# A change to a kernel

A Trainium2 kernel in raw Bass. Each change is traced through the code before it is run; then its result is given, and at the end why.

## The inputs

The reference program's inputs, by name, type and shape:

~~~text
x: float32 [16, 512, 512]
ctx_1024: float32 [16, 512, 512]
mask_Bx1xSxS2_fk1: float32 [16, 1, 512, 512]
L0_xattn_Wq: float32 [512, 1024]
L0_xattn_bq: float32 [1024]
L0_xattn_Wk: float32 [512, 1024]
L0_xattn_bk: float32 [1024]
L0_xattn_Wv: float32 [512, 1024]
L0_xattn_bv: float32 [1024]
L0_xattn_Wo: float32 [1024, 512]
L0_xattn_bo: float32 [512]
L0_xattn_gamma: float32 [512]
L0_xattn_beta: float32 [512]
~~~

## The kernel

This version passes the check below. Parts that the changes do not touch are left out, as marked.

~~~python
from contextlib import ExitStack
import concourse.bass as bass
from concourse import mybir
F32 = mybir.dt.float32
F16 = mybir.dt.float16
ALU = mybir.AluOpType
ACT = mybir.ActivationFunctionType
AXIS = mybir.AxisListType
P = 128
B, S, D = 16, 512, 512
H, DH = 16, 64
WIDTH = H * DH
PAIRS = H // 2
GROUP = 4
GW = GROUP * P
QT, KT, DT = S // P, S // P, D // P
TILES = 2 * QT
E_TILES = 8
POOL_TILES = (7,)
VECTOR_TILES = tuple(i for i in range(TILES) if i not in POOL_TILES)
SCORE_SCALE = 1.0 / 8.0
# ... lines 22 to 25 left out
DMA = 16
# ... lines 27 to 36 left out
def cross_attention(nc, x, xt, ct, mask, wq, bq, wk, bk, wv, bv, wo, bo, gamma, beta, out):
    ctx = ExitStack()
    with ctx:
# ... lines 40 to 45 left out
        def aligned_base():
            return -(-nc.sbuf_base // 32) * 32
        def stage(name, shape, at):
            return nc.alloc_sbuf_tensor_at(name, shape, F32, offset=at)
# ... lines 50 to 52 left out
        p16 = sb("p16", [P, QT, 2, 2, S], F16)
        pT_at = aligned_base()
        pT = sb("pT", [P, 2, QT, 2, 2, KT, P], F16)
# ... lines 56 to 63 stand in the diff
        xc16 = {t: sb(f"{t}T16", [P, DT, 2, S], F16) for t in "xc"}
# ... lines 65 to 71 stand in the diff
        row_max, neg_max = sb("row_max", [P, 2, TILES]), sb("neg_max", [P, 2, TILES])
        row_sum, inv_sum = sb("row_sum", [P, 2, TILES]), sb("inv_sum", [P, 2, TILES])
# ... lines 74 to 83 left out
        w_max = {w: cols(PAIRS if w == "o" else DT) for w in "qkvo"}
        w_bound = {w: cols(DT) for w in "qkv"}
        b_max = {n: cols(2) for n in "qk"}
        w_total = {w: cols(2) for w in "qkvo"}
        w_scale = {w: cols(1) for w in "qkvo"}
        part, bound, scale = cols(3), cols(3), cols(3)
        product = [cols(DT) for _ in range(3)]
        qk_back, score_scale, v_scale, vo_back, undo = (cols(1) for _ in range(5))
        score_ps = ps("score_ps", [P, 4, S])
        ctx_ps = ps("ctx_ps", [P, S])
        fill_ps = ps("fill_ps", [P, FILL_BANKS, S])
        bias_in = sem("bias_in")
        rows_in = sem("rows_in")
        consts_set = sem("consts_set")
        w_in = {w: [sem(f"w{w}_in{i}") for i in range(4)] for w in "qkvo"}
        w_max_taken = {w: sem(f"w{w}_max_taken") for w in "qkvo"}
        w_summed = {w: sem(f"w{w}_summed") for w in "qkvo"}
        w_scale_step = {w: sem(f"w{w}_scale_step") for w in "qkvo"}
# ... lines 102 to 104 left out
        w_split = {w: sem(f"w{w}_split") for w in "qkvo"}
        qk_back_ready = sem("qk_back_ready")
        vo_back_ready = sem("vo_back_ready")
        bias_out_ready = sem("bias_out_ready")
        bo_ready = sem("bo_ready")
# ... lines 110 to 114 left out
        xc_max_taken = {t: sem(f"{t}_max_taken") for t in "xc"}
        bound_multiplied = sem("bound_multiplied")
        bound_summed = sem("bound_summed")
        bound_ready = sem("bound_ready")
        scale_ready = sem("scale_ready")
# ... lines 120 to 123 left out
        xc_rounded = {t: sem(f"{t}T_rounded") for t in "xc"}
        xc_scaled = {t: sem(f"{t}T_scaled") for t in "xc"}
        xc_split = {t: sem(f"{t}T_split") for t in "xc"}
        qk_ready = {w: sem(f"{w}_ready") for w in "QK"}
        qk_rounded = {w: sem(f"{w}_rounded") for w in "QK"}
        qk_split = {w: sem(f"{w}_split") for w in "QK"}
# ... lines 130 to 143 left out
        ctx_split = sem("ctx_split")
        out_ready = sem("out_ready")
# ... lines 146 to 156 left out
        def is_first(n):
            return isinstance(n, int) and n == 0
# ... lines 159 to 166 left out
        def out_no(n, q):
            return n * QT + q + 1
# ... lines 169 to 172 left out
        def split_done(n, p, i):
            eng, tiles = ("gpsimd", POOL_TILES) if i in POOL_TILES else ("vector", VECTOR_TILES)
            return p_split[eng], (n * PAIRS + p) * len(tiles) + tiles.index(i) + 1
        def fill_read(n, kind, k):
            if kind in "QK":
                return qk_split[kind], pair_no(n, k)
            if kind == "V":
                return v_split, n * 2 * KT + k + 1
# ... lines 181 to 193 stand in the diff
            body(B - 2, B - 1, None, False)
            body(B - 1, None, None, False)
        block = ctx.enter_context(nc.Block())
        @block.sync
        def _(sp):
            def load_input(n, t, tiles, early=False):
                if is_first(n) and not early:
                    return
                for i in tiles:
                    if i == 0 and not is_first(n):
                        sp.wait_ge(xc_split[t], n * DT)
                    sp.dma_start(raw_input(t, i), (xt if t == "x" else ct)[n, i * P:(i + 1) * P, :]).then_inc(
                        xc_in[DT * "xc".index(t) + i], DMA)
            def load_weight(w):
                src = {"q": wq, "k": wk, "v": wv, "o": wo}[w].rearrange("(j p) n -> p j n", p=P)
# ... lines 209 to 215 stand in the diff
                for q in tiles:
                    if not is_first(n):
                        sp.wait_ge(masked, tile_no(n - 1, PAIRS - 1, 2 * q + 1))
# ... lines 219 to 225 stand in the diff
                for q in tiles:
                    sp.wait_ge(normed, out_no(n, q))
                    sp.dma_start(out[n, q * P:(q + 1) * P, :], acc[:, q, :]).then_inc(stored[q], DMA)
            def transpose_probs(n, p, queries):
                par = p % 2
                for q in queries:
                    if q == 0 and not (is_first(n) and p < 2):
                        sp.wait_ge(pv_ready, n * PAIRS + p - 1)
                    if q == 0 and is_first(n) and p == 1:
                        sp.wait_ge(w_split["v"], PAIRS)
                    if 2 * q + 1 in POOL_TILES:
                        sp.wait_ge(*split_done(n, p, 2 * q))
                    sp.wait_ge(*split_done(n, p, 2 * q + 1))
# ... lines 239 to 241 left out
                    ).then_inc(pT_in[par][q], DMA)
            def start():
                load_input(0, "x", range(DT), early=True)
                load_weight("q")
                load_input(0, "c", range(DT), early=True)
                load_weight("k")
                load_mask(0, range(QT), early=True)
                load_weight("v")
# ... lines 250 to 259 stand in the diff
                    load_input(nxt, "c", range(0, 1))
                if here is not None:
# ... lines 262 to 308 left out
                    transpose_probs(nxt, 0, range(0, 1))
                if prev is not None:
# ... lines 311 to 317 stand in the diff
        def _(pe):
            def sum_weight_rows(w):
# ... lines 320 to 325 stand in the diff
            def sum_first_bound(c):
                pe.wait_ge(bound_multiplied, c + 1)
                nc.tensor.matmul(ctx_ps[:, BOUND_COL + c:BOUND_COL + c + 1], ones[:, :].to_broadcast([P, P]), part[:, c:c + 1], start=True,
# ... lines 329 to 338 stand in the diff
                if is_first(n):
                    return
                pe.wait_ge(bound_multiplied, 3 * n + 3)
                pe.wait_ge(ctx_split, (n - 1) * PAIRS + 3)
                nc.tensor.matmul(ctx_ps[:, BOUND_COL:BOUND_COL + 3], ones[:, :].to_broadcast([P, P]), part, start=True, stop=True).then_inc(
# ... lines 344 to 349 left out
            def fill(n, kind, k):
                bank_no = FILL_BANK[f"{kind}{k}"]
# ... lines 352 to 361 stand in the diff
                    if kind in "QK":
                        w, t = ("q", "x") if kind == "Q" else ("k", "c")
                        if k == 0:
                            pe.wait_ge(xc_split[t], n * DT + j + 1)
                        cut = slice(k * P, (k + 1) * P)
                        lhs, rhs = [w16[w][:, j, l, cut] for l in (0, 1)], [xc16[t][:, j, l, :] for l in (0, 1)]
                    elif kind == "V":
                        if k == 0:
                            pe.wait_ge(xc_split["c"], n * DT + j + 1)
# ... lines 371 to 377 left out
                    mm = products(bank, lhs, rhs, j == 0, j == parts - 1)
                mm.then_inc({"Q": qk_ready["Q"], "K": qk_ready["K"], "V": v_ready, "O": out_ready}[kind], 1)
                users[bank_no] = fill_read(n, kind, k)
            def scores(n, p, queries):
                par = p % 2
                halves = (slice(0, DH), slice(DH, P))
                for q in queries:
# ... lines 385 to 389 left out
                    for lq, lk in ((0, 0), (1, 0), (0, 1)):
                        for a in range(2):
# ... lines 392 to 395 left out
                            mm = nc.tensor.matmul(banks[a], qk16["q"][halves[a], par, lq, cut],
                                                  qk16["k"][halves[a], par, lk, :], start=lq == lk, stop=lk == 1)
                            if lk == 1:
                                mm.then_inc(s_ready, 1)
            def values(n, p):
                par, g = p % 2, p // GROUP
# ... lines 402 to 410 stand in the diff
                    if p % GROUP == 0:
                        pe.wait_ge(v_split, n * 2 * KT + g * KT + t + 1)
                    for plane, piece in ((0, 0), (0, 1), (1, 0)):
                        for a in range(2):
                            col = (2 * (p % GROUP) + a) * DH
                            mm = nc.tensor.matmul(ctx_ps[a * DH:(a + 1) * DH, :], v16[:, g, t, piece, col:col + DH],
# ... lines 417 to 429 stand in the diff
                if here is not None:
                    fill(here, "K", 3)
                    fill(here, "V", 3)
# ... lines 433 to 445 left out
                if here is not None:
                    scores(here, 4, range(0, 2))
                if prev is not None:
# ... lines 449 to 457 stand in the diff
                    values(here, 2)
                    fill(here, "Q", 6)
                    scores(here, 5, range(2, 4))
# ... lines 461 to 477 left out
                if nxt is not None:
                    fill(nxt, "Q", 1)
                if here is not None:
                    values(here, 5)
# ... lines 482 to 490 stand in the diff
                    scores(nxt, 0, range(0, 2))
                    fill(nxt, "K", 1)
                    fill(nxt, "V", 2)
# ... lines 494 to 502 left out
                if nxt is not None:
                    scores(nxt, 1, range(2, 4))
                if here is not None:
# ... lines 506 to 520 stand in the diff
                if is_first(n) and not early:
                    return
                c = "xc".index(t)
                for i in tiles:
                    if i == 0:
                        act.wait_ge(scale_ready, c + 1 if is_first(n) else bound_no(n))
                        if not is_first(n):
                            act.wait_ge(qk_ready["QK"[c]], n * PAIRS)
                            if t == "c":
                                act.wait_ge(v_ready, n * 2 * KT)
                    nc.scalar.activation(xc16[t][:, i, 0, :], raw_input(t, i), ACT.Copy,
                                         scale=scale[:, c:c + 1]).then_inc(xc_rounded[t], 1)
# ... lines 533 to 551 left out
            def exponentials(n, p, tiles):
                for i in tiles:
                    if i % 2 == 0:
                        act.wait_ge(max_negated, query_no(n, p, i // 2))
                    if is_first(n) and p == 0 and i == 0:
                        act.wait_ge(w_split["q"], PAIRS)
                    if not (is_first(n) and p == 0 and i < E_TILES):
                        at_pair, tile = (p, i - E_TILES) if i >= E_TILES else (p - 1, i - E_TILES + TILES)
                        act.wait_ge(*split_done(n, at_pair, tile))
                    nc.scalar.activation(probs[:, i % E_TILES, :], score_ps[:, i % 4, :], ACT.Exp,
                                         bias=neg_max[:, p % 2, i:i + 1],
                                         accum_out=row_sum[:, p % 2, i:i + 1]).then_inc(exp_done, 1)
            def round_probs(n, p, tiles):
                for i in tiles:
                    q, a = i // 2, i % 2
                    if a == 0:
                        if is_first(n) and p == 0 and i == 0:
                            act.wait_ge(w_split["k"], PAIRS)
# ... lines 570 to 572 left out
                            act.wait_ge(sum_inverted, group_no(n, p, i // 4))
                    nc.scalar.activation(p16[:, q, a, 0, :], probs[:, i % E_TILES, :], ACT.Copy,
# ... lines 575 to 585 stand in the diff
                    if q == 0:
# ... lines 587 to 602 stand in the diff
                    evacuate(here, "V", 3)
                    exponentials(here, 2, range(1, 3))
                    round_probs(here, 1, range(6, 8))
# ... lines 606 to 621 left out
                    round_probs(here, 3, range(5, 8))
                    exponentials(here, 4, range(1, 4))
                    round_context(here, 1)
# ... lines 625 to 630 stand in the diff
                    standardize(prev, range(0, 1))
                if here is not None:
                    evacuate(here, "V", 5)
# ... lines 634 to 693 left out
                if nxt is not None:
                    evacuate(nxt, "K", 0)
                if here is not None:
# ... lines 697 to 704 stand in the diff
                    standardize(prev, range(3, 4))
                if here is not None:
                    round_probs(here, 7, range(3, 8))
# ... lines 708 to 723 left out
                if nxt is not None:
                    evacuate(nxt, "K", 2)
# ... lines 726 to 734 stand in the diff
                each = 2 if w == "o" else 1
# ... lines 736 to 742 stand in the diff
                n = PAIRS if w == "o" else DT
                nc.vector.tensor_reduce(w_total[w][:, 0:1], ctx_ps[:, W_COL[w]:W_COL[w] + n], AXIS.X, ALU.add).then_inc(
                    w_scale_step[w], 1)
                dve.wait_ge(w_scale_step[w], 1)
                nc.vector.tensor_scalar(w_total[w][:, 1:2], w_total[w][:, 0:1], 1.0 / (W_ROWS[w] * W_ROW[w]), FLOOR, ALU.mult,
                                        ALU.max).then_inc(w_scale_step[w], 1)
                dve.wait_ge(w_scale_step[w], 2)
                nc.vector.reciprocal(w_scale[w], w_total[w][:, 1:2]).then_inc(w_scale_ready[w], 1)
                dve.wait_ge(w_scale_ready[w], 1)
            def weight_bound(w):
                nc.vector.tensor_scalar(w_bound[w], w_max[w], w_scale[w], 1.0, ALU.mult, ALU.max).then_inc(
                    w_bound_ready[w], 1)
                dve.wait_ge(w_bound_ready[w], 1)
                if w == "v":
                    nc.vector.tensor_scalar(w_bound[w], w_bound[w], QK_CAP / V_CAP, 1.0, ALU.mult, ALU.mult).then_inc(
                        w_bound_ready[w], 1)
                    dve.wait_ge(w_bound_ready[w], 2)
                else:
                    if w == "q":
                        dve.wait_ge(bias_in, 3 * DMA)
                    nc.vector.tensor_reduce(b_max[w][:, 0:1], bias_col[w][:, :], AXIS.X, ALU.max,
                                            apply_absolute_value=True).then_inc(w_bound_ready[w], 1)
                    dve.wait_ge(w_bound_ready[w], 2)
# ... lines 766 to 773 stand in the diff
                                                   op1=ALU.subtract).then_inc(w_split[w], 1)
            def multiply_bound(c):
                t, w = "xcc"[c], "qkv"[c]
# ... lines 777 to 782 stand in the diff
                                        FLOOR, ALU.mult, ALU.max).then_inc(bound_ready, 1)
                dve.wait_ge(bound_ready, done)
                nc.vector.reciprocal(scale[:, cut], bound[:, cut]).then_inc(scale_ready, 1)
            def input_maximum(n, t, tiles, early=False):
                if is_first(n) and not early:
                    return
                c = "xc".index(t)
                for i in tiles:
                    if i == 0 and not is_first(n):
                        dve.wait_ge(bound_multiplied, 3 * n)
                    dve.wait_ge(xc_in[DT * c + i], (n + 1) * DMA)
                    nc.vector.tensor_reduce(xc_max[t][:, i:i + 1], raw_input(t, i), AXIS.X, ALU.max,
                                            apply_absolute_value=True).then_inc(xc_max_taken[t], 1)
# ... lines 796 to 813 left out
            def scale_back_scores(n):
                dve.wait_ge(bound_ready, 2 if is_first(n) else bound_no(n))
                if is_first(n):
                    dve.wait_ge(qk_back_ready, 1)
                else:
                    dve.wait_ge(masked, n * PAIRS * TILES)
                nc.vector.tensor_scalar(score_scale, bound[:, 0:1], bound[:, 1:2], qk_back, ALU.mult, ALU.mult).then_inc(
                    score_scale_ready, 1)
            def value_scale(n, early=False):
                if is_first(n) and not early:
                    return
                dve.wait_ge(scale_ready, bound_no(n))
                if not is_first(n):
                    dve.wait_ge(v_split, n * 2 * KT)
                nc.vector.tensor_scalar(v_scale, bound[:, 1:2], scale[:, 2:3], 1.0, ALU.mult, ALU.mult).then_inc(
                    v_scale_ready, 1)
# ... lines 830 to 836 left out
            def mask_and_max(n, p, tiles):
                for i in tiles:
# ... lines 839 to 844 left out
                    nc.vector.tensor_tensor_reduce(
                        out=score_ps[:, i % 4, :], in0=score_ps[:, i % 4, :], in1=mask_sb[:, q, :],
                        scale=score_scale, scalar=-3.0e38, op0=ALU.mult, op1=ALU.max,
                        accum_out=row_max[:, p % 2, i:i + 1]).then_inc(masked, 1)
            def invert_sums(n, p, j):
                dve.wait_ge(sum_scaled, group_no(n, p, j))
                cut = slice(4 * j, 4 * j + 4)
                nc.vector.reciprocal(inv_sum[:, p % 2, cut], down_sum[:, p % 2, cut]).then_inc(sum_inverted, 1)
            def split_probs(n, p, tiles):
                for i in tiles:
                    q, a = i // 2, i % 2
                    dve.wait_ge(p_rounded, tile_no(n, p, i))
                    nc.vector.scalar_tensor_tensor(
                        out=p16[:, q, a, 1, :], in0=probs[:, i % E_TILES, :], scalar=inv_sum[:, p % 2, i:i + 1],
                        in1=p16[:, q, a, 0, :], op0=ALU.mult, op1=ALU.subtract).then_inc(p_split["vector"], 1)
# ... lines 860 to 864 left out
            def evacuate(n, kind, k):
# ... lines 866 to 872 left out
                elif kind == "V":
                    dve.wait_ge(v_rounded, n * 2 * KT + k + 1)
                    half = k // KT
# ... lines 876 to 885 left out
            def take_stats(n, tiles):
                for q in tiles:
                    dve.wait_ge(acc_added, out_no(n, q))
                    nc.vector.bn_stats(stats[:, q, :], acc[:, q, :]).then_inc(stats_done, 1)
            def take_moments(n):
                for q in range(QT):
                    dve.wait_ge(stats_done, out_no(n, q))
                    nc.vector.bn_aggr(moments[:, q, :], stats[:, q, :]).then_inc(moments_done, 1)
            def add_bias_output():
# ... lines 895 to 914 stand in the diff
                    split_probs(here, 1, range(5, 6))
                if nxt is not None:
# ... lines 917 to 922 stand in the diff
                    take_stats(prev, range(0, 1))
# ... lines 924 to 964 left out
                if prev is not None:
# ... lines 966 to 971 stand in the diff
                if here is not None:
                    mask_and_max(here, 4, range(4, 8))
# ... lines 974 to 980 left out
                    take_moments(prev)
# ... lines 982 to 994 stand in the diff
                    mask_and_max(here, 5, range(4, 7))
# ... lines 996 to 1034 left out
                if nxt is not None:
# ... lines 1036 to 1038 left out
                    scale_back_scores(nxt)
                if here is not None:
# ... lines 1041 to 1054 stand in the diff
                if here is not None:
                    split_probs(here, 7, range(3, 7))
# ... lines 1057 to 1080 left out
                if nxt is not None:
# ... lines 1082 to 1084 left out
                    split_probs(nxt, 1, range(1, 3))
                    invert_sums(nxt, 1, 1)
# ... lines 1087 to 1100 stand in the diff
            nc.gpsimd.memset(half4, -0.5).then_inc(consts_set, 1)
            nc.gpsimd.memset(minus4, -1.0).then_inc(consts_set, 1)
            nc.gpsimd.memset(ones[:, :], 1.0).then_inc(consts_set, 1)
            pool.wait_ge(consts_set, 4)
            def scale_input(n, t, tiles):
                c = "xc".index(t)
                for i in tiles:
                    pool.wait_ge(xc_rounded[t], n * DT + i + 1)
                    pool.wait_ge(xc_max_taken[t], n * DT + i + 1)
                    nc.gpsimd.tensor_scalar(raw_input(t, i), raw_input(t, i), scale[:, c:c + 1], 1.0, ALU.mult,
# ... lines 1111 to 1117 stand in the diff
                for c, w in enumerate("qk"):
                    if is_first(n):
                        pool.wait_ge(scale_ready, c + 1)
                    else:
                        pool.wait_ge(scale_ready, bound_no(n))
                        pool.wait_ge(qk_split[w.upper()], n * PAIRS)
                    nc.gpsimd.tensor_scalar(bias_sb[w][:, :], bias_col[w][:, :], scale[:, c:c + 1], w_scale[w], ALU.mult,
                                            ALU.mult).then_inc(bias_scaled, 1)
            def negate_max(n, p, queries):
                for q in queries:
                    pool.wait_ge(masked, tile_no(n, p, 2 * q + 1))
                    cut = slice(2 * q, 2 * q + 2)
                    nc.gpsimd.tensor_scalar(neg_max[:, p % 2, cut], row_max[:, p % 2, cut], -1.0, 1.0, ALU.mult,
                                            ALU.mult).then_inc(max_negated, 1)
            def scale_sums(n, p, j):
                pool.wait_ge(exp_done, tile_no(n, p, 4 * j + 3))
                cut = slice(4 * j, 4 * j + 4)
                nc.gpsimd.tensor_scalar(down_sum[:, p % 2, cut], row_sum[:, p % 2, cut], P_DOWN, 1.0, ALU.mult,
                                        ALU.mult).then_inc(sum_scaled, 1)
            def normalize_probs(n, p, tiles):
                for i in tiles:
                    pool.wait_ge(p_rounded, tile_no(n, p, i))
                    nc.gpsimd.tensor_scalar(probs[:, i % E_TILES, :], probs[:, i % E_TILES, :],
                                            inv_sum[:, p % 2, i:i + 1], 1.0, ALU.mult, ALU.mult).then_inc(
                        p_normalized, 1)
            def split_probs(n, p, tiles):
                for i in tiles:
                    q, a = i // 2, i % 2
                    sem_done, count = split_done(n, p, i)
                    pool.wait_ge(p_normalized, count)
                    nc.gpsimd.tensor_tensor(p16[:, q, a, 1, :], probs[:, i % E_TILES, :], p16[:, q, a, 0, :],
                                            ALU.subtract).then_inc(sem_done, 1)
# ... lines 1150 to 1155 left out
            def deviation(n):
# ... lines 1157 to 1163 left out
                nc.gpsimd.tensor_tensor(shift, neg_mean, rstd, ALU.mult).then_inc(shift_done, 1)
            def scale_out(n, tiles):
                for q in tiles:
                    i = out_no(n, q)
                    pool.wait_ge(centered, i)
                    nc.gpsimd.tensor_tensor(acc[:, q, :], acc[:, q, :], gamma_b[:, :], ALU.mult).then_inc(scaled, 1)
            def shift_out(n, tiles):
                for q in tiles:
# ... lines 1172 to 1177 stand in the diff
                if here is not None:
                    scale_sums(here, 2, 0)
# ... lines 1180 to 1294 left out
                if nxt is not None:
# ... lines 1296 to 1298 left out
                    negate_max(nxt, 1, range(3, 4))
                    split_probs(nxt, 0, range(7, 8))
# ... lines 1301 to 1307 stand in the diff
    import numpy as _np
    import concourse.bacc as _bacc
# ... lines 1310 to 1325 left out
~~~

## The check

Each version is built for the chip and then run in the instruction-level simulator with its race detector on. The run must end, and the outputs must be finite and agree with the reference within bounds. A version can fail by a data race, a semaphore race, a deadlock, NaN or inf, wrong values, a read of memory that it has not written, or a refusal by the build. The simulator fills memory that was never written with NaN and refuses most reads of bytes that still belong to an earlier tile.

## Change 1, to the kernel above

~~~diff
--- before.py
+++ after.py
@@ -56,8 +56,7 @@
         ctx_at = aligned_base()
         ctx16 = sb("ctx16", [P, PAIRS, 2, S], F16)
         staged = {"q": stage("wq_staged", [P, DT, WIDTH], probs_at), "k": stage("wk_staged", [P, DT, WIDTH], p16_at),
-                  "v": stage("wv_staged", [P, DT, WIDTH], pT_at + DT * WIDTH * 4),
-                  "o": stage("wo_staged", [P, PAIRS, D], ctx_at)}
+                  "v": stage("wv_staged", [P, DT, WIDTH], pT_at + DT * WIDTH * 4)}
         raw = sb("raw", [P, 2, DT, S])
         w16 = {w: sb(f"w{w}16", [P, DT, 2, WIDTH], F16) for w in "qkv"}
         w16["o"] = sb("wo16", [P, PAIRS, 2, D], F16)
@@ -65,7 +64,10 @@
         qk16 = {t: sb(f"{t}16", [P, 2, 2, S], F16) for t in "qk"}
         v16 = sb("v16", [P, 2, KT, 2, GW], F16)
         mask_sb = sb("mask_sb", [P, QT, S])
+        acc_at = aligned_base()
         acc = sb("acc", [P, QT, D])
+        wo_low = stage("wo_low", [P, PAIRS // 2, D], acc_at)
+        wo_high = stage("wo_high", [P, PAIRS // 2, D], ctx_at + PAIRS // 2 * 2 * S * 2)
         bo_b, gamma_b, beta_b = sb("bo_b", [P, D]), sb("gamma_b", [P, D]), sb("beta_b", [P, D])
         bias_col = {n: sb(f"b{n}_col", [P, PAIRS]) for n in "qkv"}
         bias_sb = {n: sb(f"b{n}_scaled", [P, PAIRS]) for n in "qk"}
@@ -181,13 +183,18 @@
             return acc_added, out_no(n, k)
         def raw_input(t, i):
             return raw[:, "xc".index(t), i, :]
+        def wo_tiles(js):
+            half = PAIRS // 2
+            return wo_low[:, js, :] if js.start < half else wo_high[:, js.start - half:js.stop - half, :]
+        def weight_rows(w, js):
+            return wo_tiles(js) if w == "o" else staged[w][:, js, :]
         def weight_tile(w, j):
             if w == "o":
-                return staged["o"][:, j, :], w16["o"][:, j, 0, :], w16["o"][:, j, 1, :]
+                return wo_tiles(slice(j, j + 1))[:, 0, :], w16["o"][:, j, 0, :], w16["o"][:, j, 1, :]
             cut = slice(j // DT * GW, (j // DT + 1) * GW)
             return staged[w][:, j % DT, cut], w16[w][:, j % DT, 0, cut], w16[w][:, j % DT, 1, cut]
-        def batches(eng, body):
-            body(None, None, 0, False)
+        def batches(opening, body):
+            opening()
             body(None, 0, 1, True)
             for b in range(1, B - 1):
                 body(b - 1, b, b + 1, False)
@@ -209,7 +216,7 @@
                 each = 2 if w == "o" else 1
                 for i in range(4):
                     js = slice(i * each, (i + 1) * each)
-                    sp.dma_start(staged[w][:, js, :], src[:, js, :]).then_inc(w_in[w][i], DMA)
+                    sp.dma_start(weight_rows(w, js), src[:, js, :]).then_inc(w_in[w][i], DMA)
             def load_mask(n, tiles, early=False):
                 if is_first(n) and not early:
                     return
@@ -219,7 +226,10 @@
                     sp.dma_start(mask_sb[:, q, :], mask[n, 0, q * P:(q + 1) * P, :]).then_inc(mask_in[q], DMA)
             def load_acc(n, tiles):
                 for q in tiles:
-                    if not is_first(n):
+                    if is_first(n):
+                        sp.wait_ge(w_split["o"], PAIRS)
+                        sp.wait_ge(bias_out_ready, 1)
+                    else:
                         sp.wait_ge(stored[q], n * DMA)
                     sp.dma_start(acc[:, q, :], x[n, q * P:(q + 1) * P, :]).then_inc(acc_in[q], DMA)
             def store(n, tiles):
@@ -250,10 +260,10 @@
                 for dst, vec in ((bo_b, bo), (gamma_b, gamma), (beta_b, beta)):
                     sp.dma_start(dst[:, :], vec.partition_broadcast(P)).then_inc(rows_in, DMA)
                 load_weight("o")
+            def opening():
+                start()
+                transpose_probs(0, 0, range(0, 2))
             def body(prev, here, nxt, first):
-                opening = prev is None and here is None
-                if opening:
-                    start()
                 if prev is not None:
                     load_acc(prev, range(1, 2))
                 if nxt is not None:
@@ -311,7 +321,7 @@
                     store(prev, range(1, 4))
                 if nxt is not None:
                     transpose_probs(nxt, 0, range(1, 2))
-            batches(sp, body)
+            batches(opening, body)
             for q in range(QT):
                 sp.wait_ge(stored[q], B * DMA)
         @block.tensor
@@ -320,6 +330,8 @@
                 if w == "q":
                     pe.wait_ge(consts_set, 4)
                 pe.wait_ge(w_max_taken[w], 4)
+                if w == "o":
+                    pe.wait_ge(ctx_split, 1)
                 n = PAIRS if w == "o" else DT
                 nc.tensor.matmul(ctx_ps[:, W_COL[w]:W_COL[w] + n], ones[:, :].to_broadcast([P, P]), w_max[w], start=True, stop=True).then_inc(
                     w_summed[w], 1)
@@ -329,10 +341,11 @@
                                  stop=True).then_inc(bound_summed, 1)
             def bias_output():
                 pe.wait_ge(vo_back_ready, 1)
-                pe.wait_ge(scale_ready, 3)
+                pe.wait_ge(ctx_split, 2)
                 pe.wait_ge(bias_in, 3 * DMA)
                 for j in range(PAIRS):
-                    mm = nc.tensor.matmul(ctx_ps[:, :], bias_col["v"][:, j:j + 1].to_broadcast([P, P]), staged["o"][:, j, :],
+                    mm = nc.tensor.matmul(ctx_ps[:, :], bias_col["v"][:, j:j + 1].to_broadcast([P, P]),
+                                          wo_tiles(slice(j, j + 1))[:, 0, :],
                                           start=j == 0, stop=j == PAIRS - 1)
                 mm.then_inc(bias_out_ready, 1)
             def bound_inputs(n):
@@ -352,10 +365,9 @@
                 bank = fill_ps[:, bank_no, :]
                 if bank_no in users:
                     pe.wait_ge(*users[bank_no])
-                fresh = is_first(n) and k == 0
-                if fresh and kind in "VO":
-                    pe.wait_ge(w_split[kind.lower()], PAIRS)
-                elif is_first(n) and kind in "QK" and k in (0, GROUP):
+                if is_first(n) and kind == "O" and k == 0:
+                    pe.wait_ge(w_split["o"], PAIRS)
+                elif is_first(n) and kind in "QKV" and k in (0, GROUP):
                     pe.wait_ge(w_split[kind.lower()], DT * (1 + k // GROUP))
                 parts = PAIRS if kind == "O" else DT
                 for j in range(parts):
@@ -402,9 +414,13 @@
                 for q in range(QT):
                     pe.wait_ge(pT_in[par][q], turn_no(n, p))
                 if is_first(n) and p == 0:
-                    pe.wait_ge(bo_ready, 1)
+                    pe.wait_ge(bound_ready, 3)
                 else:
                     pe.wait_ge(ctx_split, n * PAIRS + p)
+                if is_first(n) and p == 1:
+                    pe.wait_ge(w_scale_step["o"], 1)
+                if is_first(n) and p == 2:
+                    pe.wait_ge(bo_ready, 1)
                 if p == 3:
                     pe.wait_ge(bound_ready, bound_no(min(n + 1, LAST) if isinstance(n, int) else n + 1))
                 for t in range(KT):
@@ -417,13 +433,28 @@
                                                   pT[:, par, :, a, plane, t, :], start=t == 0 and plane == piece,
                                                   stop=t == KT - 1 and plane == 1)
                 mm.then_inc(pv_ready, 1)
+            def opening():
+                sum_weight_rows("q")
+                sum_first_bound(0)
+                sum_weight_rows("k")
+                sum_first_bound(1)
+                fill(0, "Q", 0)
+                fill(0, "Q", 1)
+                fill(0, "K", 0)
+                scores(0, 0, range(0, 2))
+                fill(0, "K", 1)
+                fill(0, "Q", 2)
+                scores(0, 0, range(2, 4))
+                scores(0, 1, range(0, 2))
+                sum_weight_rows("v")
+                sum_first_bound(2)
+                fill(0, "K", 2)
+                fill(0, "V", 0)
+                scores(0, 1, range(2, 4))
+                fill(0, "V", 1)
+                fill(0, "V", 2)
+                scores(0, 2, range(0, 2))
             def body(prev, here, nxt, first):
-                opening = prev is None and here is None
-                if opening:
-                    sum_weight_rows("q")
-                    sum_first_bound(0)
-                    sum_weight_rows("k")
-                    sum_first_bound(1)
                 if here is not None and not first:
                     users.update((FILL_BANK[f"{kind}{k}"], fill_read(here - 1 + ahead, kind, k))
                                  for kind, k, ahead in (("V", 2, 1), ("K", 2, 1), ("O", 0, 0)))
@@ -449,9 +480,15 @@
                     fill(prev, "O", 3)
                 if here is not None:
                     fill(here, "Q", 5)
+                if first:
+                    sum_weight_rows("o")
+                if here is not None:
                     values(here, 1)
                     scores(here, 4, range(2, 4))
                     fill(here, "K", 5)
+                if first:
+                    bias_output()
+                if here is not None:
                     fill(here, "V", 5)
                     fill(here, "V", 6)
                     scores(here, 5, range(0, 2))
@@ -482,9 +519,6 @@
                     scores(here, 7, range(2, 4))
                 if nxt is not None:
                     fill(nxt, "K", 0)
-                if opening:
-                    sum_weight_rows("v")
-                    sum_first_bound(2)
                 if nxt is not None:
                     fill(nxt, "V", 0)
                     fill(nxt, "V", 1)
@@ -506,15 +540,12 @@
                     fill(here, "O", 0)
                 if nxt is not None:
                     scores(nxt, 2, range(0, 2))
-                if opening:
-                    sum_weight_rows("o")
-                    bias_output()
-            batches(pe, body)
+            batches(opening, body)
         @block.scalar
         def _(act):
-            def round_weight(w):
+            def round_weight(w, tiles):
                 act.wait_ge(w_scale_ready[w], 1)
-                for j in range(PAIRS):
+                for j in tiles:
                     src, hi, lo = weight_tile(w, j)
                     nc.scalar.activation(hi, src, ACT.Copy, scale=w_scale[w]).then_inc(w_rounded[w], 1)
             def round_input(n, t, tiles, early=False):
@@ -575,11 +606,12 @@
                                          scale=inv_sum[:, p % 2, i:i + 1]).then_inc(p_rounded, 1)
             def round_context(n, p):
                 act.wait_ge(pv_ready, pair_no(n, p))
-                if p == 0:
-                    if is_first(n):
+                if is_first(n):
+                    if p == PAIRS // 2:
                         act.wait_ge(w_split["o"], PAIRS)
-                    else:
-                        act.wait_ge(out_ready, out_no(n - 1, QT - 1))
+                        act.wait_ge(bias_out_ready, 1)
+                elif p == 0:
+                    act.wait_ge(out_ready, out_no(n - 1, QT - 1))
                 nc.scalar.activation(ctx16[:, p, 0, :], ctx_ps[:, :], ACT.Copy, scale=P_DOWN).then_inc(ctx_rounded, 1)
             def standardize(n, tiles):
                 for q in tiles:
@@ -587,16 +619,36 @@
                         act.wait_ge(shift_done, n + 1)
                     nc.scalar.activation(acc[:, q, :], acc[:, q, :], ACT.Identity, scale=rstd[:, q:q + 1],
                                          bias=shift[:, q:q + 1]).then_inc(centered, 1)
+            def opening():
+                for n, vec in (("q", bq), ("k", bk), ("v", bv)):
+                    with nc.allow_non_contiguous_dma(reason="once, 1024 values to columns"):
+                        act.dma_start(bias_col[n][:, :], vec.rearrange("(j p) -> p j", p=P)).then_inc(bias_in, DMA)
+                round_weight("q", range(0, DT))
+                round_input(0, "x", range(DT), early=True)
+                round_weight("q", range(DT, PAIRS))
+                round_weight("k", range(0, DT))
+                round_input(0, "c", range(DT), early=True)
+                round_weight("k", range(DT, PAIRS))
+                evacuate(0, "Q", 0)
+                evacuate(0, "Q", 1)
+                evacuate(0, "K", 0)
+                exponentials(0, 0, range(0, 4))
+                evacuate(0, "K", 1)
+                exponentials(0, 0, range(4, 8))
+                round_probs(0, 0, range(0, 4))
+                evacuate(0, "Q", 2)
+                round_weight("v", range(0, DT))
+                round_probs(0, 0, range(4, 8))
+                exponentials(0, 1, range(0, 4))
+                round_weight("v", range(DT, PAIRS))
+                evacuate(0, "K", 2)
+                evacuate(0, "V", 0)
+                exponentials(0, 1, range(4, 8))
+                evacuate(0, "V", 1)
+                evacuate(0, "V", 2)
+                round_probs(0, 1, range(0, 4))
+                exponentials(0, 2, range(0, 1))
             def body(prev, here, nxt, first):
-                opening = prev is None and here is None
-                if opening:
-                    for n, vec in (("q", bq), ("k", bk), ("v", bv)):
-                        with nc.allow_non_contiguous_dma(reason="once, 1024 values to columns"):
-                            act.dma_start(bias_col[n][:, :], vec.rearrange("(j p) -> p j", p=P)).then_inc(bias_in, DMA)
-                    round_weight("q")
-                    round_input(0, "x", range(DT), early=True)
-                    round_weight("k")
-                    round_input(0, "c", range(DT), early=True)
                 if here is not None:
                     round_probs(here, 1, range(4, 6))
                     evacuate(here, "K", 3)
@@ -625,6 +677,9 @@
                     evacuate(here, "Q", 5)
                     exponentials(here, 4, range(4, 6))
                     evacuate(here, "K", 5)
+                if first:
+                    round_weight("o", range(0, PAIRS))
+                if here is not None:
                     exponentials(here, 4, range(6, 8))
                     round_probs(here, 4, range(0, 4))
                 if prev is not None:
@@ -697,8 +752,6 @@
                     exponentials(here, 7, range(4, 6))
                     round_context(here, 5)
                     exponentials(here, 7, range(6, 8))
-                if opening:
-                    round_weight("v")
                 if nxt is not None:
                     evacuate(nxt, "V", 0)
                 if prev is not None:
@@ -726,9 +779,7 @@
                     exponentials(nxt, 1, range(4, 8))
                     round_probs(nxt, 1, range(0, 4))
                     exponentials(nxt, 2, range(0, 1))
-                if opening:
-                    round_weight("o")
-            batches(act, body)
+            batches(opening, body)
         @block.vector
         def _(dve):
             def weight_maxima(w):
@@ -736,7 +787,7 @@
                 for i in range(4):
                     dve.wait_ge(w_in[w][i], DMA)
                     js = slice(i * each, (i + 1) * each)
-                    nc.vector.tensor_reduce(w_max[w][:, js], staged[w][:, js, :], AXIS.X, ALU.max,
+                    nc.vector.tensor_reduce(w_max[w][:, js], weight_rows(w, js), AXIS.X, ALU.max,
                                             apply_absolute_value=True).then_inc(w_max_taken[w], 1)
             def weight_scale(w):
                 dve.wait_ge(w_summed[w], 1)
@@ -766,8 +817,8 @@
                     nc.vector.tensor_scalar(b_max[w][:, 1:2], b_max[w][:, 0:1], w_scale[w], 1.0, ALU.mult,
                                             ALU.mult).then_inc(w_bound_ready[w], 1)
                     dve.wait_ge(w_bound_ready[w], 3)
-            def split_weight(w):
-                for j in range(PAIRS):
+            def split_weight(w, tiles):
+                for j in tiles:
                     dve.wait_ge(w_rounded[w], j + 1)
                     src, hi, lo = weight_tile(w, j)
                     nc.vector.scalar_tensor_tensor(out=lo, in0=src, scalar=w_scale[w], in1=hi, op0=ALU.mult,
@@ -777,6 +828,12 @@
                 nc.vector.tensor_tensor_reduce(
                     out=product[c], in0=xc_max[t], in1=w_bound[w], scale=1.0, scalar=0.0 if w == "v" else b_max[w][:, 1:2],
                     op0=ALU.mult, op1=ALU.add, accum_out=part[:, c:c + 1]).then_inc(bound_multiplied, 1)
+            def split_first_context():
+                for i in range(DT):
+                    dve.wait_ge(xc_rounded["c"], i + 1)
+                    nc.vector.scalar_tensor_tensor(out=xc16["c"][:, i, 1, :], in0=raw_input("c", i), scalar=scale[:, 1:2],
+                                                   in1=xc16["c"][:, i, 0, :], op0=ALU.mult,
+                                                   op1=ALU.subtract).then_inc(xc_split["c"], 1)
             def take_bound(cut, done):
                 dve.wait_ge(bound_summed, done)
                 nc.vector.tensor_scalar(bound[:, cut], ctx_ps[:, BOUND_COL + cut.start:BOUND_COL + cut.stop], 1.0 / QK_CAP,
@@ -895,20 +952,62 @@
                 dve.wait_ge(rows_in, 3 * DMA)
                 dve.wait_ge(bias_out_ready, 1)
                 nc.vector.tensor_tensor(bo_b[:, :], ctx_ps[:, :], bo_b[:, :], ALU.add).then_inc(bo_ready, 1)
+            def opening():
+                input_maximum(0, "x", range(DT), early=True)
+                weight_maxima("q")
+                weight_scale("q")
+                weight_bound("q")
+                dve.wait_ge(xc_max_taken["x"], DT)
+                multiply_bound(0)
+                input_maximum(0, "c", range(DT), early=True)
+                take_bound(slice(0, 1), 1)
+                split_weight("q", range(0, DT))
+                weight_maxima("k")
+                weight_scale("k")
+                weight_bound("k")
+                dve.wait_ge(xc_max_taken["c"], DT)
+                multiply_bound(1)
+                split_weight("q", range(DT, 6))
+                take_bound(slice(1, 2), 2)
+                nc.vector.tensor_scalar(qk_back, w_total["q"][:, 1:2], w_total["k"][:, 1:2], SCORE_SCALE, ALU.mult,
+                                        ALU.mult).then_inc(qk_back_ready, 1)
+                split_weight("k", range(0, DT))
+                split_first_context()
+                scale_back_scores(0)
+                evacuate(0, "Q", 0)
+                evacuate(0, "Q", 1)
+                evacuate(0, "K", 0)
+                split_weight("q", range(6, PAIRS))
+                mask_and_max(0, 0, range(0, 4))
+                split_weight("k", range(DT, PAIRS))
+                mask_and_max(0, 0, range(4, 8))
+                invert_sums(0, 0, 0)
+                evacuate(0, "K", 1)
+                weight_maxima("v")
+                split_probs(0, 0, range(0, 2))
+                weight_scale("v")
+                weight_bound("v")
+                multiply_bound(2)
+                evacuate(0, "Q", 2)
+                take_bound(slice(2, 3), 3)
+                value_scale(0, early=True)
+                split_probs(0, 0, range(2, 4))
+                invert_sums(0, 0, 1)
+                split_weight("v", range(0, DT))
+                mask_and_max(0, 1, range(0, 4))
+                split_probs(0, 0, range(4, 7))
+                split_weight("v", range(DT, PAIRS))
+                evacuate(0, "K", 2)
+                evacuate(0, "V", 0)
+                mask_and_max(0, 1, range(4, 8))
+                evacuate(0, "V", 1)
+                invert_sums(0, 1, 0)
+                evacuate(0, "V", 2)
+                split_probs(0, 1, range(0, 3))
+                invert_sums(0, 1, 1)
+                mask_and_max(0, 2, range(0, 4))
+                split_probs(0, 1, range(3, 4))
             def body(prev, here, nxt, first):
-                opening = prev is None and here is None
-                if opening:
-                    for c, (t, w) in enumerate((("x", "q"), ("c", "k"))):
-                        input_maximum(0, t, range(DT), early=True)
-                        weight_maxima(w)
-                        weight_scale(w)
-                        weight_bound(w)
-                        dve.wait_ge(xc_max_taken[t], DT)
-                        multiply_bound(c)
-                        split_weight(w)
-                        take_bound(slice(c, c + 1), c + 1)
-                    nc.vector.tensor_scalar(qk_back, w_total["q"][:, 1:2], w_total["k"][:, 1:2], SCORE_SCALE, ALU.mult,
-                                            ALU.mult).then_inc(qk_back_ready, 1)
                 if here is not None:
                     split_probs(here, 1, range(4, 5))
                     evacuate(here, "K", 3)
@@ -917,6 +1016,9 @@
                     input_maximum(nxt, "c", range(0, 1))
                 if here is not None:
                     evacuate(here, "V", 3)
+                if first:
+                    weight_maxima("o")
+                if here is not None:
                     split_probs(here, 1, range(6, 7))
                     invert_sums(here, 2, 0)
                 if prev is not None:
@@ -966,6 +1068,11 @@
                     evacuate(prev, "O", 3)
                 if here is not None:
                     split_probs(here, 3, range(5, 7))
+                if first:
+                    weight_scale("o")
+                    nc.vector.tensor_scalar(vo_back, w_total["v"][:, 1:2], w_total["o"][:, 1:2], 1.0, ALU.mult,
+                                            ALU.mult).then_inc(vo_back_ready, 1)
+                if here is not None:
                     invert_sums(here, 4, 0)
                 if prev is not None:
                     take_stats(prev, range(3, 4))
@@ -982,13 +1089,21 @@
                 if here is not None:
                     split_probs(here, 4, range(0, 3))
                     invert_sums(here, 4, 1)
+                if first:
+                    split_weight("o", range(0, DT))
                 if nxt is not None:
                     bound_products(nxt)
                 if here is not None:
                     mask_and_max(here, 5, range(0, 4))
                     evacuate(here, "V", 5)
+                if first:
+                    add_bias_output()
+                if here is not None:
                     split_probs(here, 4, range(3, 4))
                     evacuate(here, "V", 6)
+                if first:
+                    split_weight("o", range(DT, PAIRS))
+                if here is not None:
                     split_probs(here, 4, range(4, 6))
                     split_context(here, 2)
                     invert_sums(here, 5, 0)
@@ -1041,14 +1156,6 @@
                     split_probs(here, 7, range(0, 3))
                     split_context(here, 5)
                     invert_sums(here, 7, 1)
-                if opening:
-                    weight_maxima("v")
-                    weight_scale("v")
-                    weight_bound("v")
-                    multiply_bound(2)
-                    take_bound(slice(2, 3), 3)
-                    split_weight("v")
-                    value_scale(0, early=True)
                 if nxt is not None:
                     evacuate(nxt, "V", 0)
                     mask_and_max(nxt, 0, range(0, 4))
@@ -1087,14 +1194,7 @@
                     mask_and_max(nxt, 2, range(2, 3))
                     split_probs(nxt, 1, range(3, 4))
                     mask_and_max(nxt, 2, range(3, 4))
-                if opening:
-                    weight_maxima("o")
-                    weight_scale("o")
-                    nc.vector.tensor_scalar(vo_back, w_total["v"][:, 1:2], w_total["o"][:, 1:2], 1.0, ALU.mult,
-                                            ALU.mult).then_inc(vo_back_ready, 1)
-                    split_weight("o")
-                    add_bias_output()
-            batches(dve, body)
+            batches(opening, body)
         @block.gpsimd
         def _(pool):
             nc.gpsimd.memset(eps4, LN_EPS).then_inc(consts_set, 1)
@@ -1111,7 +1211,7 @@
                                             ALU.mult).then_inc(xc_scaled[t], 1)
             def split_input(n, t, tiles):
                 for i in tiles:
-                    pool.wait_ge(xc_scaled[t], n * DT + i + 1)
+                    pool.wait_ge(xc_scaled[t], (n if t == "x" else n - 1) * DT + i + 1)
                     nc.gpsimd.tensor_tensor(xc16[t][:, i, 1, :], raw_input(t, i), xc16[t][:, i, 0, :],
                                             ALU.subtract).then_inc(xc_split[t], 1)
             def scale_biases(n):
@@ -1172,6 +1272,23 @@
                     i = out_no(n, q)
                     pool.wait_ge(scaled, i)
                     nc.gpsimd.tensor_tensor(acc[:, q, :], acc[:, q, :], beta_b[:, :], ALU.add).then_inc(normed, 1)
+            def opening():
+                for i in range(DT):
+                    scale_input(0, "x", range(i, i + 1))
+                    split_input(0, "x", range(i, i + 1))
+                scale_biases(0)
+                negate_max(0, 0, range(0, 2))
+                scale_sums(0, 0, 0)
+                negate_max(0, 0, range(2, 4))
+                scale_sums(0, 0, 1)
+                normalize_probs(0, 0, range(7, 8))
+                split_probs(0, 0, range(7, 8))
+                negate_max(0, 1, range(0, 3))
+                scale_sums(0, 1, 0)
+                negate_max(0, 1, range(3, 4))
+                negate_max(0, 2, range(0, 1))
+                scale_sums(0, 1, 1)
+                negate_max(0, 2, range(1, 2))
             def body(prev, here, nxt, first):
                 if prev is not None:
                     add_bo(prev, range(1, 2))
@@ -1301,7 +1418,7 @@
                     negate_max(nxt, 2, range(0, 1))
                     scale_sums(nxt, 1, 1)
                     negate_max(nxt, 2, range(1, 2))
-            batches(pool, body)
+            batches(opening, body)
 _INS = ['x', 'ctx_1024', 'mask_Bx1xSxS2_fk1', 'L0_xattn_Wq', 'L0_xattn_bq', 'L0_xattn_Wk', 'L0_xattn_bk',
         'L0_xattn_Wv', 'L0_xattn_bv', 'L0_xattn_Wo', 'L0_xattn_bo', 'L0_xattn_gamma', 'L0_xattn_beta']
 def kernel(**inputs):
~~~

### Trace

1. The hunks, in the diff's order.
 - Layout: `staged["o"]` goes; `wo_low` lies over `acc`, `wo_high` over the upper half of `ctx16`.
 - Helpers: `wo_tiles`, `weight_rows`; `batches` calls `opening()` instead of `body(None, None, 0, False)`.
 - SP: `load_weight` target; `load_acc` gains first-batch waits on `w_split["o"]`, `bias_out_ready`; `opening` is `start` plus `transpose_probs(0, 0, 0..1)`.
 - PE: new waits in `sum_weight_rows`, `bias_output`, `values`; V fills wait for half a weight; `opening` added; the "o" work moves into the first body (`ctx_ps`).
 - ACT: `round_weight` takes tiles; `round_context` waits at p = 4; `opening` added; "o" rounding moves.
 - DVE: `split_weight` takes tiles; `split_first_context` added; `opening` added; "o" work spread over the first body.
 - Pool: `split_input` count changes for c; `opening` added.

2. Overlays. `acc` is 4·512·4 = 8192 bytes, and `wo_low` is 4·512·4 = 8192. `ctx16` is 8·2·512·2 = 16384 bytes; `wo_high` starts 8192 in and ends at 16384, so it covers pairs 4..7 exactly. The load slices are 0:2, 2:4, 4:6, 6:8, and the last two map to 0:2 and 2:4 of `wo_high`. Can `ctx16[:, 4]` be written while wo is still read? `if p == PAIRS // 2: act.wait_ge(w_split["o"], PAIRS)` with `act.wait_ge(bias_out_ready, 1)` covers both the DVE and the PE reader. `load_acc` has the same two waits for `acc`. No bytes are added.

3. Half weights. `weight_tile` puts columns 0..511 in tiles 0..3 and 512..1023 in 4..7. V0 waits for 4 and V4 for 8, matching `half = k // KT`. Closed.

4. First context split. The DVE writes `xc16["c"]` low from unscaled raw data times `scale[:, 1:2]`, after `xc_rounded["c"]` reaches i + 1. It gives four increments of `xc_split["c"]`. Pool does not increment `xc_scaled["c"]` for batch 0, and `(n if t == "x" else n - 1) * DT + i + 1` gives 1..4 for n = 1. The count agrees. Raw c is reloaded only after `xc_split["c"]` reaches 4.

5. `ctx_ps` in the opening. The q row sum is read by `weight_scale`, and bound 0 waits for `bound_multiplied` 1, which follows that read. The k row sum waits for `w_max_taken["k"]` 4, after `take_bound(0:1)` has waited for its own `bound_ready`. The v row sum follows `take_bound(1:2)` likewise. `values(0, 0)` waits for `bound_ready` 3, so the bound 2 read is over. In the first body the "o" row sum waits for `ctx_split` 1, `values(0, 1)` for `w_scale_step["o"]` 1, `bias_output` for `ctx_split` 2, and `values(0, 2)` for `bo_ready` 1. Writer and reader of the bank are ordered each time.

6. Do the opening queues advance through pair 0? DVE: q and k halves, Q0, Q1, K0, then masks 0..3 and 4..7. PE gives scores tiles 0..3, then K1, Q2, then tiles 4..7. `FILL_BANK` is left out, so whether Q2 shares a bank with K1 cannot be told. Taking distinct banks, `exp_done` reaches 8, Pool runs `scale_sums(0, 0, 0)` and `(0, 0, 1)`, and the DVE passes `invert_sums(0, 0, 0)`, the v scale (PE sums v after `scores(0, 1, 0..1)`), and `invert_sums(0, 0, 1)`.

7. Pair 1. The DVE runs `mask_and_max(0, 1, 0..3)`, `split_probs(0, 0, 4..6)`, the last v splits, K2, V0 and `mask_and_max(0, 1, 4..7)`. The mask count is now 16. Pool, past `normalize_probs` and `split_probs` of tile 7, runs `negate_max(0, 1, 0..2)`, `scale_sums(0, 1, 0)` (third `sum_scaled`) and `negate_max(0, 1, 3)`. ACT runs the exponentials of pair 1, bringing `exp_done` to 16. The DVE goes through V1, `invert_sums(0, 1, 0)`, V2 and `split_probs(0, 1, 0..2)`.

8. What does each queue hold next? The DVE lines are
 `invert_sums(0, 1, 1)`
 `mask_and_max(0, 2, range(0, 4))`.
 The first begins with `dve.wait_ge(sum_scaled, group_no(n, p, j))`: two groups per pair, so this is the fourth increment. The Pool lines are
 `negate_max(0, 2, range(0, 1))`
 `scale_sums(0, 1, 1)`.
 The first begins with `pool.wait_ge(masked, tile_no(n, p, 2 * q + 1))` for pair 2, tile 1: 2·8 + 1 + 1 = 18.

9. Can something else supply either count? The printed code increments `masked` only in `mask_and_max`, and the DVE has issued 16. Tiles 0 and 1 of pair 2 lie behind its wait for the fourth `sum_scaled`. That increment comes only from Pool's `scale_sums(0, 1, 1)`, behind Pool's wait for `masked` 18. The helpers `group_no` and `tile_no` are left out, but every use names the completed group or tile, and a smaller count would not cover the operand it guards. So the DVE waits for Pool and Pool waits for the DVE. Both waits sit in their engine's own stream, and the Trainium skill's architecture page gives each engine one instruction stream with its own program counter, so neither can step over its wait.

10. Does the old body show the same pair? Pool's old tail also has `negate_max(nxt, 2, range(0, 1))` before `scale_sums(nxt, 1, 1)`. On the DVE, the tail after `invert_sums(nxt, 1, 1)` prints `mask_and_max(nxt, 2, range(2, 3))`, so tiles 0 and 1 were masked in separate calls, in lines left out, with room before the inversion. The new opening merges all four tiles into one call after the inversion. The difference is real and lies in the changed lines.

11. Remaining place. In the first body `values(0, 1)` needs `w_scale_step["o"]`, so `split_context(0, 1)` must follow `weight_scale("o")` on the DVE; that line is left out. It is reached only after the stop in step 9.

12. Weighing. The overlays, half-weight counts and `ctx_ps` turns close. The crossed order of steps 8 and 9 is met in the opening on every schedule, with only constants in the indices. The forecast is that DVE and Pool stop before the first batch's body, and the run never ends.

Verdict before the run: it deadlocks (chance of passing: 3 in 100).

### Result

The version deadlocked.

~~~text
DeadlockException: Deadlock detected!
simulate(): machine quiescent with 29 timeline(s) still parked — deadlock:
  core 0 I-106: parked on SemWait { wait: SyncWait { sync_type: semaphore, id: 210, ant_name: Some("p_split_vector"), wait_mode: sem_ge_imm, wait_value: Some(11), wait_reg: None }, receive_overhead_ns: 0 }
  core 0 I-17217: parked on SemWait { wait: SyncWait { sync_type: semaphore, id: 205, ant_name: Some("max_negated"), wait_mode: sem_ge_imm, wait_value: Some(9), wait_reg: None }, receive_overhead_ns: 4 }
  core 0 I-2167: parked on SemWait { wait: SyncWait { sync_type: semaphore, id: 199, ant_name: Some("K_split"), wait_mode: sem_ge_imm, wait_value: Some(4), wait_reg: None }, receive_overhead_ns: 12 }
  core 0 I-23380: parked on SemWait { wait: SyncWait { sync_type: semaphore, id: 208, ant_name: Some("sum_scaled"), wait_mode: sem_ge_imm, wait_value: Some(4), wait_reg: None }, receive_overhead_ns: 7 }
[cut]
~~~

## Trying a fix

Steps 8 and 9 found it: `sum_scaled` 4 is the DVE's wait in `invert_sums(0, 1, 1)`; `max_negated` 9 is ACT awaiting Pool's `negate_max(0, 2, range(0, 1))`. The message is cut before Pool's `masked` 18. Masking pair 2 must precede the inversion, keeping Pool's order.

~~~diff
--- before.py
+++ after.py
@@ -1005,6 +1005,6 @@
                 evacuate(0, "V", 2)
                 split_probs(0, 1, range(0, 3))
+                mask_and_max(0, 2, range(0, 4))
                 invert_sums(0, 1, 1)
-                mask_and_max(0, 2, range(0, 4))
                 split_probs(0, 1, range(3, 4))
             def body(prev, here, nxt, first):
~~~

The four masks need only the scores that PE issues at the end of its opening, after the exponentials of pair 1. They raise `masked` to 20, Pool passes 18, scales the sums and frees the inversion. No count or byte changes. The main risk is a second fault in the first body, where the order of `split_context(0, 1)` and `weight_scale("o")` rests on left-out lines. Chance of passing: 85 in 100.

The patched version passed the check.

The run confirms that the crossed waits are gone and that no second fault shows in the check; the patched version was not run on a chip. The patch cures the fault and weakens no wait. With Pool's order kept, only the masks of tiles 0 and 1 of pair 2 must precede the inversion, since Pool's wait is for `masked` 18; the patch puts all four there. Moving Pool's `scale_sums(0, 1, 1)` ahead of its `negate_max(0, 2, range(0, 1))` would also break the cycle.

## Why change 1 failed

Two in-order queues must not each be held at a wait whose increment stands behind the other's wait. One such wait alone is harmless, as long as the other queue's wait can be met; the cycle is the fault. The rule comes from the code's waits and from the skill's architecture page, by which each engine has its own instruction stream. Before the change tiles 0 and 1 of pair 2 were masked in the loop tail, likely ahead of `invert_sums(nxt, 1, 1)` in lines left out. The hang page lists unsatisfiable semaphore waits as a cause, so a chip would hang too (not run).

The trace in hindsight. The forecast was right. Steps 8 and 9 decided it, and both hold. Step 10 placed the old masks of tiles 0 and 1 in lines left out, an inference; the diff's lines start directly after `invert_sums(nxt, 1, 1)`, which supports "room before the inversion". Step 9 took the left-out helpers `group_no` and `tile_no` from their uses, and the parked value 4 confirms the first. Step 6 assumed distinct banks for K1 and Q2. The run got past that place, and the patched version leaves it unchanged. Step 11 left the place of `split_context(0, 1)` open; the pass of the patched version settles that it does not block there.

To carry over. When a prologue is written out separately for each engine, pair every wait on one queue with its increment on another and check that the waits ahead of those increments never lead back to the first wait, above all where calls of the old loop tail have been merged.
